# A change to a kernel

A Trainium2 kernel in raw Bass. Each change is traced through the code before it is run; then its result is given, and at the end why.

## The inputs

From the reference program:

~~~python
kernel_name = 'mk_seq_postln_d2_jaxref_r8_9a7290'
~~~

The reference program's inputs, by name, type and shape:

~~~text
L0_attn_hidden_states: float32 [8, 512, 128]
L0_attn_Wq: float32 [128, 1024]
L0_attn_Wk: float32 [128, 1024]
L0_attn_Wv: float32 [128, 1024]
L0_attn_Wo: float32 [1024, 128]
L0_attn_rel_bias_table: float32 [32, 16]
L0_ffn_gate_W: float32 [128, 8]
L0_ffn_gate_b: float32 [8]
L0_ffn_W1: float32 [8, 128, 256]
L0_ffn_b1: float32 [8, 256]
L0_ffn_W2: float32 [8, 256, 128]
L0_ffn_b2: float32 [8, 128]
L0_ffn_ln_gamma: float32 [128]
L0_ffn_ln_beta: float32 [128]
L1_attn_qkv_w: float32 [128, 384]
L1_attn_qkv_b: float32 [384]
L1_attn_qn_scale: float32 [8]
L1_attn_qn_bias: float32 [8]
L1_attn_kn_scale: float32 [8]
L1_attn_kn_bias: float32 [8]
L1_attn_ttt_gate: float32 [128, 512]
L1_attn_ttt_val: float32 [128, 512]
L1_attn_ttt_proj: float32 [512, 128]
L1_attn_proj_w: float32 [128, 128]
L1_attn_proj_b: float32 [128]
L1_ffn_norm_weight: float32 [128]
L1_ffn_router_weight: float32 [16, 128]
L1_ffn_router_bias: float32 [16]
L1_ffn_fc1_weight: float32 [16, 512, 128]
L1_ffn_fc1_bias: float32 [16, 512]
L1_ffn_fc2_weight: float32 [16, 128, 512]
L1_ffn_fc2_bias: float32 [16, 128]
~~~

## The kernel

This version passes the check below. Parts that the changes do not touch are left out, as marked.

~~~python
from contextlib import ExitStack
import math
import numpy as np
import concourse.bass as bass
from concourse import mybir
from concourse.alu_op_type import AluOpType as ALU
F32 = mybir.dt.float32
F32R = mybir.dt.float32r
BF16 = mybir.dt.bfloat16
I32 = mybir.dt.int32
U32 = mybir.dt.uint32
ACT = mybir.ActivationFunctionType
# ... lines 13 to 16 left out
N_TOK = BATCH * SEQ
TILES = N_TOK // P
CHUNKS = N_TOK // 512
# ... lines 20 to 32 left out
class Core:
# ... lines 34 to 37 left out
    def sem(self, name):
        self.n += 1
        self.semaphores.append(self.nc.alloc_semaphore(f"{name}_{self.n}"))
        return self.semaphores[-1]
# ... lines 42 to 51 left out
def prepare(core, ins, keep):
# ... lines 53 to 57 left out
    keep["x_in"] = x_in = core.sem("x_in")
    with ExitStack() as st:
# ... lines 60 to 65 left out
        b_in, zeroed, line_done, line_copied, line_out, w_hi_ready = (core.sem(n) for n in names)
        w_in = [core.sem(f"w_in{i}") for i in range(3)]
# ... lines 68 to 105 left out
def attention(core, ins, keep):
# ... lines 107 to 116 left out
    with ExitStack() as st:
# ... lines 118 to 132 left out
        (score_done, scored, inv_ready, turn_done, turned_hi, turned_lo, ctx_done, ctx_ready,
         val_done, val_hi, val_lo, qk_done, qk_hi, qk_lo, x_turned, x_hi, x_lo, sum_done, scaled_ready, added) = (core.sem(n) for n in names)
        exp_done = [core.sem(f"exp_done{a}") for a in range(2)]
        bias_in, wo_in = [core.sem(f"bias_in{i}") for i in range(HEADS // 2)], core.sem("wo_in")
# ... lines 137 to 144 left out
        def _(sp):
            for h in range(HEADS):
                src = bass.AP(bias_line.tensor, h * 2 * SEQ, [[1, P], [1, BIAS_W]])
# ... lines 148 to 423 left out
class Norms:
    GROUPS, G = 4, TILES // 4
    def __init__(self, core, st, scales=1, ends=None):
# ... lines 427 to 432 left out
        (self.eps_ready, self.seen, self.summed, self.parted, self.pooled, self.squared, self.var_ready, self.rooted,
         self.inv_ready, self.shift_ready) = (core.sem("norm_" + n) for n in (
# ... lines 435 to 486 left out
def gates_0(core, ins, keep):
# ... lines 488 to 490 left out
    with ExitStack() as st:
# ... lines 492 to 496 left out
        did, exp_done, rank_ready, b1_turned = (core.sem(n) for n in ("did", "exp_done", "rank_ready", "b1_turned"))
# ... lines 498 to 538 left out
def places_0(core, keep):
    nc = core.nc
    hot, top, source, expert, home = (keep[k] for k in ("hot", "top", "source", "expert", "home"))
    R, K = 2, SLOT_TILES
    with ExitStack() as st:
        ones, before = core.sb(st, "ones", [P, P]), core.sb(st, "before", [P, P])
# ... lines 545 to 560 left out
        ones_ready, const_ready, counted, did, low_ready, sq_ready, in_lane_ready, what_ready, looked_up, paired, pair_out = (core.sem(n) for n in names)
# ... lines 562 to 609 left out
        def _(dve):
# ... lines 611 to 656 left out
            then(dve.tensor_copy(home[:, :], place[:, 1, :]))
# ... lines 658 to 661 left out
def experts_0(core, keep, i):
# ... lines 663 to 669 left out
    with ExitStack() as st:
# ... lines 671 to 677 left out
        (x_turned, x_ready, own_ready, h_done, hT_by_act, hT_by_dve, y_done, y_ready, row_ready) = (core.sem(n) for n in names)
        gathered, sent = [core.sem(f"gathered{j}") for j in range(X_RING)], [core.sem(f"sent{j}") for j in range(ROW_RING)]
# ... lines 680 to 688 left out
        def _(pool):
            if i == 0:
                pool.wait_ge(keep["x_out"], 64)
            for n in range(SLOT_TILES):
# ... lines 693 to 695 left out
                pool.indirect_dma_start(out=xg[r][:, :], out_offset=None, in_=table,
                                        in_offset=bass.IndirectOffsetOnAxis(ap=source[:, i, n:n + 1], axis=0)).then_inc(gathered[r], 16)
        @block.tensor
        def _(pe):
# ... lines 700 to 713 left out
            def second_layer(m, e):
# ... lines 715 to 718 left out
                for f in range(F):
                    mm = pe.matmul(y_ps[m % 2][:, 0:D], hT[m % 2][:, f, :], w2[:, bass.ds(F * e + f, 1), :].rearrange("p a d -> p (a d)"),
# ... lines 721 to 734 left out
        def _(act):
            four = None
            def copy_own(n):
# ... lines 738 to 743 left out
                act.copy(own[n % W_RING][:, :], flat(w1[:, bass.ds(four[n % 4], 1), :])).then_inc(own_ready, 1)
# ... lines 745 to 754 left out
            for n in range(STEPS):
                if live(n):
                    act.wait_ge(x_turned, n + 1)
                    if n >= 2:
                        act.wait_ge(h_done, n - 1)
                    act.copy(xgT[n % 2][:, :], x_ps[n % 2][:, 0:P]).then_inc(x_ready, 1)
                if live(n - 1):
                    hidden(n - 1)
                if live(n + 2):
                    copy_own(n + 2)
        @block.vector
        def _(dve):
            def hidden(m):
                dve.wait_ge(h_done, m + 1)
                if m >= 2:
                    dve.wait_ge(y_done, m - 1)
                dve.tensor_scalar(hT[m % 2][:, 1, :], h_ps[m % 2][1][:, 0:P], own[m % W_RING][:, H_0 + 1:H_0 + 2], 0.0,
                                  ALU.add, ALU.max).then_inc(hT_by_dve, 1)
            def add_row(m, e):
                rows, r = xg[m % X_RING], m % ROW_RING
                x_row, weight = rows[:, X_AT:X_AT + D], rows[:, WEIGHT_AT:WEIGHT_AT + 1]
                dve.wait_ge(y_done, m + 1)
                dve.tensor_tensor(y[m % 2][:, :], y_ps[m % 2][:, 0:D], flat(b2[:, bass.ds(e, 1), :]), ALU.add).then_inc(y_ready, 1)
                dve.wait_ge(y_ready, m + 1)
                if m >= ROW_RING:
                    dve.wait_ge(sent[r], 16 * (m // ROW_RING))
                if i == 0:
                    dve.scalar_tensor_tensor(row[r][:, 0:D], y[m % 2][:, :], 0.5, x_row, ALU.mult, ALU.add)
                    dve.tensor_copy(row[r][:, 2 * D:], rows[:, WEIGHT_AT + 1:])
                dve.scalar_tensor_tensor(row[r][:, SUM_AT:SUM_AT + D], y[m % 2][:, :], weight, x_row, ALU.mult, ALU.add).then_inc(row_ready, 1)
            if i == 0:
                dve.wait_ge(keep["w_in"], 80)
            for n in range(1, STEPS):
                if live(n - 1):
                    hidden(n - 1)
                if live(n - 2):
                    if (n - 2) % 4 == 0:
                        four = experts_of(dve, n - 2)
                    add_row(n - 2, four[(n - 2) % 4])
        @block.sync
        def _(sp):
            for m in range(SLOT_TILES):
                r = m % ROW_RING
                sp.wait_ge(row_ready, m + 1)
                sp.dma_start(result.rearrange("(j p) w -> p j w", p=P)[:, m, :], row[r][:, :]).then_inc(sent[r], 16)
            for r in range(ROW_RING):
                sp.wait_ge(sent[r], 16 * (SLOT_TILES // ROW_RING))
TTT_HEADS, HD = 16, 8
HID = 512
HC = HID // P
def home_ttt(core, st, keep):
    keep["gate"], keep["val"], keep["projT"] = (core.sb(st, n, [P, HID]) for n in ("gate", "valw", "projT"))
    keep["proj"] = core.sb(st, "proj", [P, HC, D])
    keep["v"] = core.sb(st, "v", [P, TILES, D])
    keep["ones"], keep["shift_columns"] = core.sb(st, "ones", [P, P]), core.sb(st, "shift_columns", [P, 2])
    keep["shift"] = core.sb(st, "shift", [P, 2 * D])
    keep["k_parts"] = keep["q_parts"] = [core.sb(st, f"turned_{half}", [P, N_TOK], F32R) for half in ("hi", "lo")]
def finish_and_project(core, ins, keep, gamma, beta):
    nc = core.nc
    x, ident, qk, v, ones, turned = (keep[k] for k in ("x", "ident", "qk", "v", "ones", "k_parts"))
    ALL_W, ALL_B, V_AT, HEADS_2 = 5 * D, 8 * D, 4 * D, 2 * TTT_HEADS
    with ExitStack() as st:
        f = core.sb(st, "f", [P, TILES, D])
        inner, outer = Norms(core, st), Norms(core, st)
        w, b = core.sb(st, "w_all", [P, ALL_W]), core.sb(st, "b_all", [2, ALL_B])
        b_hi, b_parts, halves = core.sb(st, "b_hi", [2, ALL_B], F32R), core.sb(st, "b_parts", [2, ALL_B], F32R), core.sb(st, "halves", [2, 1])
        ones_r = core.sb(st, "ones_r", [2, P], F32R)
        small = core.sb(st, "small", [P, 4, HD])
        scale, shift = core.sb(st, "scale", [P, 2 * D]), keep["shift"]
        tiny = core.sb(st, "tiny", [P, 1])
        xT = [core.sb(st, f"xT{i}", [P, 512]) for i in range(2)]
        sq = [core.sb(st, f"sq{i}", [P, 2, 2 * D]) for i in range(2)]
        length, inv = core.sb(st, "length", [P, TILES, HEADS_2]), core.sb(st, "inv", [P, TILES, HEADS_2])
        bank = lambda name: core.ps(st, name, [P, 512])
        x_ps, k_ps, qk_ps, v_ps = bank("x_ps"), bank("k_ps"), [bank(f"qk_ps{i}") for i in range(4)], [bank(f"v_ps{i}") for i in range(2)]
        G, GROUPS = inner.G, inner.GROUPS
        columns_of = keep["shift_columns"]
        names = ("w_in", "b_in", "small_in", "rest_in", "ones_ready", "laid", "w_ready", "b_done", "plus_ready", "by_inner", "shaped", "summed", "by_outer",
                 "x_turned", "xT_ready", "qk_done", "v_done", "v_copied", "squared", "measured", "rooted", "raised", "inv_ready", "unit",
                 "k_turned", "k_hi", "k_lo", "consts_turned", "proj_copied", "columns_ready")
        (w_in, b_in, small_in, rest_in, ones_ready, laid, w_ready, b_done, plus_ready, by_inner, shaped, summed, by_outer,
         x_turned, xT_ready, qk_done, v_done, v_copied, squared, measured, rooted, raised, inv_ready, unit,
         k_turned, k_hi, k_lo, consts_turned, proj_copied, columns_ready) = (core.sem(n) for n in names)
        fetched = [core.sem(f"fetched{c}") for c in range(CHUNKS)]
        block = st.enter_context(nc.Block())
        of = inner.of
        along = lambda row, n: row.unsqueeze(1).to_broadcast([P, n, D])
        columns = lambda c: slice(512 * c, 512 * (c + 1))
        @block.sync
        def _(sp):
            for i, name in enumerate(("qn_scale", "qn_bias", "kn_scale", "kn_bias")):
                sp.dma_start(small[:, i, :], ins["L1_attn_" + name].partition_broadcast(P)).then_inc(small_in, 16)
            for at, frm, to in ((0, 0, 2 * D), (V_AT, 2 * D, 3 * D)):
                sp.dma_start(w[:, at:at + to - frm], ins["L1_attn_qkv_w"][:, frm:to]).then_inc(w_in, 16)
            sp.dma_start(b[:, 0:2 * D], ins["L1_attn_qkv_b"][0:2 * D].partition_broadcast(2)).then_inc(b_in, 16)
            for i in range(4):
                sp.dma_start(b[:, V_AT + i * D:V_AT + (i + 1) * D], ins["L1_attn_qkv_b"][2 * D:3 * D].partition_broadcast(2)).then_inc(b_in, 16)
            sp.dma_start(keep["proj"][:, :, :], ins["L1_attn_ttt_proj"].rearrange("(c p) d -> p c d", p=P)).then_inc(rest_in, 16)
            sp.dma_start(keep["gate"][:, :], ins["L1_attn_ttt_gate"]).then_inc(rest_in, 16)
            sp.dma_start(keep["val"][:, :], ins["L1_attn_ttt_val"]).then_inc(rest_in, 16)
# ... lines 855 to 862 stand in the diff
            outer.constants(pool)
            fetch(0)
            pool.memset(tiny[:, :], 1e-6).then_inc(ones_ready, 1)
            pool.memset(ones[:, :], 1.0).then_inc(ones_ready, 1)
            pool.iota(halves[:, :], pattern=[[0, 1]], base=0, channel_multiplier=-1, allow_small_or_imprecise_dtypes=True).then_inc(ones_ready, 1)
            pool.wait_ge(small_in, 64)
            for i, wide in enumerate((scale, shift, scale, shift)):
                half = wide[:, (i // 2) * D:(i // 2 + 1) * D].rearrange("p (h d) -> p h d", d=HD)
                pool.tensor_copy(half, small[:, i, :].unsqueeze(1).to_broadcast([P, TTT_HEADS, HD])).then_inc(laid, 1)
            for g in range(1, GROUPS):
                fetch(g)
            pool.wait_ge(k_lo, CHUNKS)
        @block.tensor
        def _(pe):
            def turn_x(c):
                pe.wait_ge(by_outer, 4 * (c + 1))
                if c >= 1:
                    pe.wait_ge(xT_ready, c)
                for j in range(4):
                    mm = pe.transpose(x_ps[:, j * P:(j + 1) * P], x[:, 4 * c + j, :], ident[:, :])
                mm.then_inc(x_turned, 1)
            def project(p):
                c, pair = p // 2, (2 * p, 2 * p + 1)
                of_tile = lambda t: slice(t % 4 * P, (t % 4 + 1) * P)
                for t in pair:
                    if t >= 4:
                        pe.wait_ge(unit, t - 3)
                    pe.matmul(qk_ps[t % 4][:, :], ones_r[:, :], b_parts[:, 0:V_AT], start=True, stop=False)
                if p % 2 == 0:
                    if c >= 2:
                        pe.wait_ge(v_copied, c - 1)
                    pe.matmul(v_ps[c % 2][:, :], ones_r[:, :], b_parts[:, V_AT:], start=True, stop=False, skip_group_check=True)
                    pe.wait_ge(xT_ready, c + 1)
                for t in pair:
                    pe.matmul(qk_ps[t % 4][:, :], xT[c % 2][:, of_tile(t)], w[:, 0:V_AT], start=False, stop=True).then_inc(qk_done, 1)
                for t in pair:
                    mm = pe.matmul(v_ps[c % 2][:, of_tile(t)], xT[c % 2][:, of_tile(t)], w[:, V_AT:], start=False, stop=True, skip_group_check=True)
                if p % 2:
                    mm.then_inc(v_done, 1)
            def turn_k(c):
                pe.wait_ge(unit, 4 * (c + 1))
                if c >= 1:
                    pe.wait_ge(k_lo, c)
                for j in range(4):
                    mm = pe.transpose(k_ps[:, j * P:(j + 1) * P], qk[:, 4 * c + j, D:2 * D], ident[:, :])
                mm.then_inc(k_turned, 1)
            pe.wait_ge(rest_in, 48)
            for c in range(HC):
                pe.transpose(k_ps[:, c * P:(c + 1) * P], keep["proj"][:, c, :], ident[:, :])
            pe.wait_ge(laid, 4)
            for i in range(2):
                mm = pe.transpose(x_ps[:, i * P:(i + 1) * P], shift[:, i * D:(i + 1) * D], ident[:, :])
            mm.then_inc(consts_turned, 1)
            pe.wait_ge(columns_ready, 2)
            pe.wait_ge(proj_copied, 1)
            pe.wait_ge(w_ready, 1)
            pe.wait_ge(b_done, 4)
            pe.wait_ge(shaped, 1)
            keep_busy(pe, qk_ps[3], ident, 30)
            for g in range(GROUPS):
                turn_x(2 * g)
                project(4 * g)
                if g >= 1:
                    turn_k(2 * g - 1)
                turn_x(2 * g + 1)
                project(4 * g + 1)
                project(4 * g + 2)
                turn_k(2 * g)
                project(4 * g + 3)
            turn_k(CHUNKS - 1)
        @block.scalar
        def _(act):
            def inside(g, half):
                act.wait_ge(inner.shift_ready, g + 1)
                for t in range(G * g + 4 * half, G * g + 4 * half + 4):
                    inner.apply(act, f, t).then_inc(by_inner, 1)
            def outside(g, half):
                act.wait_ge(outer.shift_ready, g + 1)
                for t in range(G * g + 4 * half, G * g + 4 * half + 4):
                    act.activation(x[:, t, :], f[:, t, :], ACT.Identity, bias=outer.shift[:, t:t + 1], scale=outer.inv[:, 0, t:t + 1]).then_inc(by_outer, 1)
            def copy_x(c):
                act.wait_ge(x_turned, c + 1)
                if c >= 2:
                    act.wait_ge(qk_done, 4 * (c - 1))
                    act.wait_ge(v_done, c - 1)
                act.copy(xT[c % 2][:, :], x_ps[:, :]).then_inc(xT_ready, 1)
            def squares(p):
                if p >= 2:
                    act.wait_ge(measured, p - 1)
                for t in (2 * p, 2 * p + 1):
                    act.wait_ge(qk_done, t + 1)
                    act.activation(sq[p % 2][:, t % 2, :], qk_ps[t % 4][:, 0:2 * D], ACT.Square).then_inc(squared, 1)
            def root(p):
                act.wait_ge(measured, p + 1)
                mine = length[:, 2 * p:2 * p + 2, :]
                act.activation(mine, mine, ACT.Sqrt).then_inc(rooted, 1)
                act.wait_ge(rooted, p + 1)
                act.activation(mine, mine, ACT.Identity, bias=tiny[:, 0:1]).then_inc(raised, 1)
            def copy_v(c):
                act.wait_ge(v_done, c + 1)
                act.copy(flat(v[:, 4 * c:4 * c + 4, :]), v_ps[c % 2][:, :]).then_inc(v_copied, 1)
            def copy_k(c):
                act.wait_ge(k_turned, c + 1)
                act.activation(turned[0][:, columns(c)], k_ps[:, :], ACT.Identity, bias=columns_of[:, 1:2]).then_inc(k_hi, 1)
            inner.warm_up(act)
            act.wait_ge(outer.eps_ready, 2)
            act.wait_ge(ones_ready, 3)
            act.copy(ones_r[:, :], ones[0:2, :]).then_inc(b_done, 1)
            act.wait_ge(b_done, 2)
            act.copy(b_hi[:, :], b[:, :]).then_inc(b_done, 1)
            act.wait_ge(consts_turned, 1)
            for i in range(2):
                act.copy(columns_of[:, i:i + 1], x_ps[:, i * P:i * P + 1]).then_inc(columns_ready, 1)
            act.wait_ge(columns_ready, 2)
            for s in range(GROUPS + 1):
                g, p = s - 1, 4 * (s - 1)
                normal, projected = s < GROUPS, s >= 1
                if normal:
                    inner.root(act, s)
                if g >= 1:
                    root(p - 1)
                if projected:
                    squares(p)
                if g >= 1:
                    copy_v(2 * g - 1)
                    copy_k(2 * g - 1)
                if projected:
                    copy_x(2 * g + 1)
                if normal:
                    inside(s, 0)
                if projected:
                    root(p)
                    squares(p + 1)
                if normal:
                    inside(s, 1)
                if projected:
                    root(p + 1)
                    copy_v(2 * g)
                    squares(p + 2)
                if normal:
                    outer.root(act, s)
                if projected:
                    copy_k(2 * g)
                if normal:
                    outside(s, 0)
                if projected:
                    root(p + 2)
                    squares(p + 3)
                if normal:
                    copy_x(2 * s)
                    outside(s, 1)
            root(4 * GROUPS - 1)
            copy_v(CHUNKS - 1)
            copy_k(CHUNKS - 1)
        @block.vector
        def _(dve):
            def see_inner(c):
                dve.wait_ge(fetched[c], 64)
                for t in range(4 * c, 4 * c + 4):
                    dve.bn_stats(inner.raw[:, t, :], f[:, t, :]).then_inc(inner.seen, 1)
            def spread(norms, g):
                for k in range(5):
                    norms.moments(dve, g, k)
            def settle(norms, g):
                norms.moments(dve, g, 6)
                norms.moments(dve, g, 7)
            def shape(c):
                mine = f[:, 4 * c:4 * c + 4, :]
                dve.wait_ge(by_inner, 4 * (c + 1))
                dve.tensor_tensor(mine, mine, along(gamma[:, :], 4), ALU.mult).then_inc(shaped, 1)
                dve.wait_ge(shaped, c + 1)
                dve.wait_ge(plus_ready, c // 2 + 1)
                dve.tensor_tensor(mine, mine, x[:, 4 * c:4 * c + 4, :], ALU.add).then_inc(summed, 1)
            def see_outer(c):
                dve.wait_ge(summed, c + 1)
                for t in range(4 * c, 4 * c + 4):
                    dve.bn_stats(outer.raw[:, t, :], f[:, t, :]).then_inc(outer.seen, 1)
            def measure(p):
                dve.wait_ge(squared, 2 * p + 2)
                dve.tensor_reduce(length[:, 2 * p:2 * p + 2, :], sq[p % 2][:, :, :].rearrange("p t (h d) -> p t h d", d=HD), AX.X, ALU.add).then_inc(measured, 1)
            def divide(p):
                dve.wait_ge(raised, p + 1)
                dve.reciprocal(inv[:, 2 * p:2 * p + 2, :], length[:, 2 * p:2 * p + 2, :]).then_inc(inv_ready, 1)
                dve.wait_ge(inv_ready, p + 1)
                for t in (2 * p, 2 * p + 1):
                    by_head = lambda a: a.rearrange("p (h d) -> p h d", d=HD)
                    dve.tensor_tensor(by_head(qk[:, t, :]), by_head(qk_ps[t % 4][:, 2 * D:4 * D]),
                                      inv[:, t, :].unsqueeze(2).to_broadcast([P, HEADS_2, HD]), ALU.mult).then_inc(unit, 1)
            def rest_of_k(c):
                dve.wait_ge(k_hi, c + 1)
                dve.scalar_tensor_tensor(turned[1][:, columns(c)], k_ps[:, :], columns_of[:, 1:2], turned[0][:, columns(c)].bitcast(F32),
                                         ALU.add, ALU.subtract).then_inc(k_lo, 1)
            for g in range(GROUPS):
                dve.tensor_tensor(x[:, of(g), :], x[:, of(g), :], along(beta[:, :], G), ALU.add).then_inc(plus_ready, 1)
            see_inner(0)
            dve.wait_ge(laid, 4)
            dve.wait_ge(b_in, 80)
            dve.tensor_tensor(b[:, 2 * D:V_AT], b[:, 0:2 * D], scale[0:2, :], ALU.mult).then_inc(b_done, 1)
            for s in range(GROUPS + 1):
                g, p = s - 1, 4 * (s - 1)
                normal, projected = s < GROUPS, s >= 1
                if normal:
                    if s >= 1:
                        see_inner(2 * s)
                    see_inner(2 * s + 1)
                    spread(inner, s)
                if g >= 1:
                    divide(p - 1)
                if normal:
                    settle(inner, s)
                if s == 0:
                    dve.wait_ge(w_in, 32)
                    dve.tensor_tensor(w[:, 2 * D:V_AT], w[:, 0:2 * D], scale[:, :], ALU.mult).then_inc(w_ready, 1)
                    dve.wait_ge(b_done, 3)
                    dve.scalar_tensor_tensor(b_parts[:, :], b_hi[:, :].bitcast(F32), halves[:, 0:1], b[:, :], ALU.mult, ALU.add).then_inc(b_done, 1)
                    dve.wait_ge(consts_turned, 1)
                    dve.tensor_copy(keep["projT"][:, :], k_ps[:, :]).then_inc(proj_copied, 1)
                if projected:
                    measure(p)
                if g >= 1:
                    rest_of_k(2 * g - 1)
                if projected:
                    divide(p)
                if normal:
                    shape(2 * s)
                if projected:
                    measure(p + 1)
                if normal:
                    see_outer(2 * s)
                    shape(2 * s + 1)
                if projected:
                    divide(p + 1)
                if normal:
                    see_outer(2 * s + 1)
                    spread(outer, s)
                if projected:
                    measure(p + 2)
                if normal:
                    settle(outer, s)
                if projected:
                    rest_of_k(2 * g)
# ... lines 1104 to 1106 left out
            rest_of_k(CHUNKS - 1)
def enter_ffn_0(core, ins, keep, gamma, beta):
# ... lines 1109 to 1112 left out
    with ExitStack() as st:
# ... lines 1114 to 1117 left out
        by_act, by_dve, turn_done, even_copied, odd_copied = (core.sem(n) for n in ("by_act", "by_dve", "turn_done", "even_copied", "odd_copied"))
# ... lines 1119 to 1144 left out
        def _(dve):
# ... lines 1146 to 1161 left out
            for c in range(2 * (LAST - 2) + 3, CHUNKS, 2):
                copy_odd(c)
        @block.scalar
        def _(act):
# ... lines 1166 to 1178 left out
            for c in range(2 * (LAST - 1), CHUNKS, 2):
                copy_even(c)
        @block.tensor
        def _(pe):
# ... lines 1183 to 1203 left out
            for c in range(4, CHUNKS):
                logits(c - 4)
                turn(c)
            for c in range(CHUNKS - 4, CHUNKS):
                logits(c)
def ffn_0(core, ins, keep):
# ... lines 1210 to 1213 left out
    with ExitStack() as st:
# ... lines 1215 to 1217 left out
        keep["b1_rows"], keep["b1_in"] = core.sb(st, "b1_rows", [E_0 * H_0 // P, P]), core.sem("b1_in")
        keep["source"] = core.sb(st, "source", [P, 2, SLOT_TILES], U32)
        keep["expert"], keep["home"] = core.sb(st, "expert", [P, 2, SLOT_TILES], I32), core.sb(st, "home", [P, TILES], U32)
        gamma, beta = core.sb(st, "gamma", [P, D]), core.sb(st, "beta", [P, D])
        keep["w_in"], keep["x_out"] = w_in, x_out = core.sem("w_in"), core.sem("x_out")
        keep["gw"], keep["gb"], keep["g_in"] = gw, gb, g_in = core.sb(st, "gw", [P, E_0]), core.sb(st, "gb", [P, E_0]), core.sem("g_in")
# ... lines 1224 to 1235 left out
def ttt_grads(core, keep, grad_ps):
# ... lines 1237 to 1241 left out
    with ExitStack() as st:
# ... lines 1243 to 1254 left out
        (kT_staged, k_staged, u_done, v_done, sg_ready, v_copied, s_ready, h_ready, c_ready, slope_ready, w_ready,
         h_turned, hT_ready, pred_done, dp_ready, dp_turned, dpT_ready, dh_done, du_ready, dv_ready,
         dwp_done, dwg_done, dwv_done, dpT_hi, w_hi, w_lo) = (core.sem(n) for n in names)
# ... lines 1258 to 1262 left out
        def _(pool):
            def step(n, r):
                p = r % 2
                if live(n):
                    if again(n):
                        pool.wait_ge(v_done, n - 1)
                    for k in range(2):
                        pool.tensor_copy(kTs[p][k][:, :], kT[k][:, bass.ds(n * P, P)]).then_inc(kT_staged, 1)
                l = n - 2
                if live(l):
                    if again(l):
                        pool.wait_ge(dwv_done, l - 1)
                    pool.tensor_tensor(ks[p][:, :], qk[:, bass.ds(l, 1), D:2 * D].rearrange("p a d -> p (a d)"), keep["shift"][:, D:2 * D], ALU.add).then_inc(k_staged, 1)
# ... lines 1276 to 1363 left out
        def _(dve):
# ... lines 1365 to 1367 left out
            def step(n, r):
# ... lines 1369 to 1396 left out
                if live(m):
                    dve.wait_ge(pred_done, m + 1)
                    row = v[:, bass.ds(m, 1), :].rearrange("p a d -> p (a d)")
                    dve.tensor_tensor(dp[q][:, :], pred_ps[:, 0, :], row, ALU.subtract).then_inc(dp_ready, 1)
            run(dve, step)
def newton_schulz(core, keep, grad_ps):
# ... lines 1403 to 1408 left out
    with ExitStack() as st:
# ... lines 1410 to 1425 left out
        (copied, squared, totals, rooted, eps_done, inv_ready, turned, const_ready, updated,
         a_done, a_ready, t_ready, aa_done, b_ready, ba_done, ba_ready,
         a2_done, a2_ready, t2_ready, aa2_done, b2_ready, g_done, g_ready,
         x_done, xT_done, x_ready, xT_ready) = (core.sem(n) for n in names)
# ... lines 1430 to 1562 left out
def output_and_route(core, ins, keep):
# ... lines 1564 to 1566 left out
    with ExitStack() as st:
# ... lines 1568 to 1578 left out
        wide = core.sb(st, "wide", [E_1, CHUNKS, SEQ])
# ... lines 1580 to 1587 left out
        (p_in, fused, fuse_copied, biased, w_hi, w_lo, u_done, sg_ready, s_ready, h_ready, o_done, added,
         r_in, w_in, rw_turned, rw_copied, by_act, ratio_ready, row_ready, turn_done, xT_ready, logits_done,
         wide_done, wide_ready, spread_out, did, exp_done, q_turned, q_hi, q_lo, by_dve) = (core.sem(n) for n in names)
        block = st.enter_context(nc.Block())
        G, LAST = norms.G, CHUNKS - 1
        PAIRED = 3
        through = lambda n: n < CHUNKS
        out_of = lambda n: 1 <= n <= CHUNKS
        chunk = lambda c: 0 <= c < CHUNKS
# ... lines 1597 to 1601 left out
        def _(sp):
# ... lines 1603 to 1607 left out
            for c in range(CHUNKS):
                sp.wait_ge(wide_ready, c + 1)
                sp.dma_start(by_expert[c * E_1:(c + 1) * E_1, :], wide[:, c, :]).then_inc(spread_out, 16)
            sp.wait_ge(spread_out, 16 * CHUNKS)
# ... lines 1612 to 1617 left out
        def _(pe):
# ... lines 1619 to 1645 left out
            def turn(c):
# ... lines 1647 to 1649 left out
                else:
                    pe.wait_ge(q_lo, CHUNKS)
# ... lines 1652 to 1659 left out
            def turn_back(c):
# ... lines 1661 to 1663 left out
                if c == CHUNKS - 1:
# ... lines 1665 to 1674 left out
            for n in range(CHUNKS):
# ... lines 1676 to 1711 left out
        def _(act):
# ... lines 1713 to 1739 left out
            for n in range(CHUNKS):
# ... lines 1741 to 1779 left out
        def _(dve):
# ... lines 1781 to 1826 left out
            for n in range(CHUNKS):
# ... lines 1828 to 1874 left out
def choose_1(core, ins, keep):
# ... lines 1876 to 1878 left out
    with ExitStack() as st:
        i32 = lambda name, shape: core.sb(st, name, shape, I32)
        diff, same, before = i32("diff", [P, P]), core.sb(st, "same", [P, P]), core.sb(st, "before", [P, P])
# ... lines 1882 to 1887 left out
        consts, same_ready, counted, summed, did = (core.sem(n) for n in ("consts", "same_ready", "counted", "summed", "did"))
# ... lines 1889 to 1891 left out
        zeroed, b1_in, b_turned = (core.sem(n) for n in ("zeroed", "b1_in", "b_turned"))
# ... lines 1893 to 1962 left out
        before_ready, sel_did, offs_done, turned, digits_ready = (core.sem(n) for n in ("before_ready", "sel_did", "offs_done", "turned", "digits_ready"))
        ones_ready = core.sem("ones_ready")
# ... lines 1965 to 2027 left out
        tables, h_ready, l_ready, weighed, part_done, slots_done, masks = (core.sem(n) for n in (
# ... lines 2029 to 2092 left out
def experts_1(core, ins, keep):
# ... lines 2094 to 2097 left out
    with ExitStack() as st:
# ... lines 2099 to 2108 left out
        (pads, w_turned, w1_ready, w2_ready, gate_ready, x_turned, x_ready, h_done, h_ready,
         y_done, y_biased, y_ready, g_ready, scattered) = (core.sem(n) for n in names)
        gathered = [core.sem(f"gathered{i}") for i in range(RING)]
# ... lines 2112 to 2122 left out
        def _(pool):
            def gather(n):
# ... lines 2125 to 2128 left out
                for a in range(HALVES):
                    k = HALVES * n + a
                    pool.indirect_dma_start(out=xe[r][:, a, :], out_offset=None, in_=rows_dram,
                                            in_offset=bass.IndirectOffsetOnAxis(ap=slots[:, k:k + 1], axis=0)).then_inc(gathered[r], 16)
            def scatter(m):
# ... lines 2134 to 2140 left out
                for a in range(HALVES):
                    k = HALVES * m + a
                    pool.indirect_dma_start(out=acc_dram, out_offset=bass.IndirectOffsetOnAxis(ap=slots[:, k:k + 1], axis=0),
                                            in_=y[m % RING][:, a, :], in_offset=None, compute_op=ALU.add).then_inc(scattered, 16)
# ... lines 2145 to 2257 left out
def combine_1(core, keep, out):
    nc = core.nc
    x, acc_dram = keep["x"], keep["acc_dram"]
    with ExitStack() as st:
# ... lines 2262 to 2266 left out
        acc_in = [core.sem(f"acc_in{g}") for g in range(GROUPS)]
        whole, cinv_ready, added, by_act, by_dve, out_sent = (core.sem(n) for n in ("whole", "cinv_ready", "added", "by_act", "by_dve", "out_sent"))
# ... lines 2269 to 2316 left out
def ffn_1(core, ins, keep, out):
# ... lines 2318 to 2320 left out
    with ExitStack() as st:
# ... lines 2322 to 2324 left out
        for name in ("rows_out", "acc_cleared", "b2_in", "b_ready"):
            keep[name] = core.sem(name)
        keep["w_in"] = [core.sem(f"w_in{i}") for i in range(W_RING)]
# ... lines 2328 to 2331 left out
    core = Core(nc)
    with ExitStack() as st:
        keep = {
            "x": core.sb(st, "x", [P, TILES, D]),
            "ident": core.sb(st, "ident", [P, P]),
            "bias_line": nc.dram_tensor("bias_line", [HEADS, 2 * SEQ], F32, kind="Internal").ap(),
        }
# ... lines 2339 to 2369 left out
~~~

## The check

Each version is built for the chip and then run in the instruction-level simulator with its race detector on. The run must end, and the outputs must be finite and agree with the reference within bounds. A version can fail by a data race, a semaphore race, a deadlock, NaN or inf, wrong values, a read of memory that it has not written, or a refusal by the build. The simulator fills memory that was never written with NaN and refuses most reads of bytes that still belong to an earlier tile. The race detector takes semaphore waits and drains, with what follows from them, as order. Queue order serves between TensorE's matmuls and transposes, except in the row-tile case below; on another engine it does not order a compute instruction's write after an earlier compute instruction's read, whatever the distance. It also counts as data races, when nothing orders them, two engines on one PSUM bank and 32-partition quadrant, reads included; two matmuls from different row tiles of one tiling mode into one bank and quadrant; and two Pool instructions in which different Q7 cores both read or both write the same 16 partitions, the cores being counted from each operand's start partition. A wait on an engine's compute instruction covers its earlier compute instructions. Most reads of SBUF or PSUM bytes last written under another tensor's name are refused, padding included.

## Change 1, to the kernel above

~~~diff
--- before.py
+++ after.py
@@ -855,8 +855,12 @@
             sp.wait_ge(rest_in, 48)
         @block.gpsimd
         def _(pool):
+            def landed(t):
+                return fetched[t // 4], 16 * (t % 4 + 1)
             def fetch(g):
                 for t in range(g * G, (g + 1) * G):
+                    if g >= 1:
+                        pool.wait_ge(*landed(t - 2))
                     pool.indirect_dma_start(out=f[:, t, :], out_offset=None, in_=keep["last_rows"],
                                             in_offset=bass.IndirectOffsetOnAxis(ap=keep["home"][:, t:t + 1], axis=0)).then_inc(fetched[t // 4], 16)
             inner.constants(pool)
~~~

### Trace

1. There is one hunk, in `finish_and_project`, on the Pool queue.
 - `landed(t)` is new. It returns the pair `fetched[t // 4], 16 * (t % 4 + 1)`.
 - In `fetch(g)`, for `g >= 1`, `pool.wait_ge(*landed(t - 2))` now stands before each gather.
 - The semaphores touched are `fetched[c]`. The gathers, their target `f[:, t, :]`, their offsets `keep["home"][:, t:t + 1]` and their increments of 16 are unaltered.

2. Constants. `Norms.G = TILES // 4` and `GROUPS = 4`. The TensorE loop runs `turn_x(2 * g)` and `turn_x(2 * g + 1)` for four groups and ends with `turn_k(CHUNKS - 1)`, so CHUNKS is 8, TILES is 32 and G is 8. Each `fetched[c]` gets four increments of 16, from tiles 4c to 4c+3, for a total of 64.

3. Names and legality. `landed` reads `fetched`, made by `fetched = [core.sem(f"fetched{c}") for c in range(CHUNKS)]` before the block. The largest index is (31 - 2) // 4 = 7, inside the list. A semaphore wait on Pool is a form already in use (`pool.wait_ge(small_in, 64)`). No operand, shape or memory is added, so the build meets nothing new.

4. Can the new waits block for ever? At tile t the wait concerns tiles up to t - 2.
 - t = 8: `fetched[1] >= 48`; tiles 4 to 7 were issued in `fetch(0)`, so the value reaches 64.
 - t = 10: `fetched[2] >= 16`; tiles 8 and 9 are issued by then.
 - t = 17: `landed(15)` gives `fetched[3] >= 64`; tiles 12 to 15 are issued.
 - t = 31: `landed(29)` gives `fetched[7] >= 32`; tiles 28, 29 and 30 are issued.
 Every threshold is at or below what has been issued, and the gathers wait for no consumer. No cycle forms.

5. Data consumers. `see_inner(c)` does `dve.wait_ge(fetched[c], 64)`, the full total, before `dve.bn_stats(inner.raw[:, t, :], f[:, t, :])`. All four gathers must then have landed. The new waits only delay issue, so the bytes of `f` and the values computed from them stay as before.

6. Which increments can satisfy each new wait? The question is whether a threshold below 64 names one set of DMAs.
 - t = 8: wait `fetched[1] >= 48`. Tiles 4, 5, 6 and 7 were all issued in `fetch(0)`, with no wait on `fetched` between them. A value of 48 may come from 4, 5, 6, or from 4, 5, 7, or from partial counts of all four.
 - t = 9: wait `fetched[1] >= 64`, the total; only the complete set meets it.
 - t = 10: wait `fetched[2] >= 16`. Tiles 8 and 9 are both in flight, since tile 9 waited only on `fetched[1]`. Either one, or a mix, reaches 16.
 - t = 11: wait `fetched[2] >= 32`, with 8, 9 and 10 issued. Tile 8 or 9 may be incomplete, for the preceding wait of 16 pinned neither.
 - t = 12: wait `fetched[2] >= 48`, with 8 to 11 issued; again ambiguous.
 - t = 30: wait `fetched[7] >= 16`, with 28 and 29 issued; the same shape on the last trip.

7. Does the single Pool queue order those completions? The Trainium skill's DMA page states that DMAs through one engine or queue are not ordered in completion, and that a DMA's 16 is made of separate +1 writes by engines that finish independently. It warns of exactly this arithmetic: with two DMAs in flight sharing one semaphore, a wait for the earlier one's count can pass on the later one's early increments. Issue order on Pool therefore gives no completion order.

8. Does anything between `fetch(0)` and t = 8 settle tiles 4 to 7? Between them stand the two memsets, the iota, `pool.wait_ge(small_in, 64)` and the `laid` copies. `small_in` counts SP loads, not gathers, and nothing there waits on `fetched[1]`. The ambiguity at t = 8 stands, and those at t = 10, 11 and 12 have no intervening instruction but these waits.

9. Weighing. Data stays protected by the waits for 64, and no block or build fault was found. The partial-count waits can be met by different increments on the program's structure alone, beginning with `fetched[1] >= 48` at t = 8. That is the description of a semaphore race, and the forecast is that the detector reports it there or at t = 10. The remaining doubt is whether the detector takes gathers on one Pool queue as completing in order.

Verdict before the run: it fails with a semaphore race (chance of passing: 10 in 100).

### Result

The version failed with a semaphore race.

~~~text
SemaphoreRace: Pool (I-21292) waits for semaphore $227 fetched1_422 >= 48, which can be met by Pool (I-21272) (incremented it to 16), Pool (I-21275) (incremented it to 32), Pool (I-21278) (incremented it to 48) and also by Pool (I-21275) (incremented it to 32), Pool (I-21278) (incremented it to 48), Pool (I-21281) (incremented it to 64): on hardware the wait may pass after either.
~~~

## Trying a fix

Step 6 of the trace found this fault, at t = 8: Pool's wait for fetched1_422 >= 48 can be met by I-21272, I-21275 and I-21278, or by I-21275, I-21278 and I-21281, four gathers in flight on one semaphore. Step 6's later partial waits share it.

~~~diff
--- before.py
+++ after.py
@@ -837,4 +837,8 @@
          k_turned, k_hi, k_lo, consts_turned, proj_copied, columns_ready) = (core.sem(n) for n in names)
         fetched = [core.sem(f"fetched{c}") for c in range(CHUNKS)]
+        def landed(t):
+            if t < G:
+                return fetched[t // 4], 64
+            return fetched[2 * (t // G) + t % 2], 16 * (t % G // 2 + 1)
         block = st.enter_context(nc.Block())
         of = inner.of
@@ -856,6 +860,4 @@
         @block.gpsimd
         def _(pool):
-            def landed(t):
-                return fetched[t // 4], 16 * (t % 4 + 1)
             def fetch(g):
                 for t in range(g * G, (g + 1) * G):
@@ -863,5 +865,5 @@
                         pool.wait_ge(*landed(t - 2))
                     pool.indirect_dma_start(out=f[:, t, :], out_offset=None, in_=keep["last_rows"],
-                                            in_offset=bass.IndirectOffsetOnAxis(ap=keep["home"][:, t:t + 1], axis=0)).then_inc(fetched[t // 4], 16)
+                                            in_offset=bass.IndirectOffsetOnAxis(ap=keep["home"][:, t:t + 1], axis=0)).then_inc(landed(t)[0], 16)
             inner.constants(pool)
             outer.constants(pool)
@@ -1022,5 +1024,6 @@
         def _(dve):
             def see_inner(c):
-                dve.wait_ge(fetched[c], 64)
+                for t in (4 * c + 2, 4 * c + 3):
+                    dve.wait_ge(*landed(t))
                 for t in range(4 * c, 4 * c + 4):
                     dve.bn_stats(inner.raw[:, t, :], f[:, t, :]).then_inc(inner.seen, 1)
~~~

Tiles 0 to 7 are awaited only by totals of 64. From tile 8 on, each parity of a group has its own semaphore, and gather t is issued after t - 2 landed, so every count names one set; DVE's 32 is followed by increments ordered after it. No semaphore is added, and each still ends at 64. Tile 8 also waits for tile 7. The remaining risk is a left-out use of `fetched` or a hidden second fault. Chance of passing: 92 in 100.

The patched version passed the check.

The run confirms the patch, though not on a chip: no race is left, and no second fault showed. It cures the fault and keeps the pacing of two gathers from tile 9 on. It gives up one overlap, tile 8 beside tile 7. The forecast's "DVE's 32 is followed by increments ordered after it" is wrong if it means DVE's wait: they are ordered after the increments counted, which suffices.

## Why change 1 failed

The rule that decides is the message's own: a wait for a count must not be satisfiable by a different set of increments that lacks one of those it counts. Before the change, `fetched[c]` was waited on only at its total of 64, which one set alone can give.

On a chip the wait could pass with another set landed, but the printed code takes no data on its strength: it only throttles the next gathers, which write other tiles of `f`, and `see_inner` still waited for 64. So only the checker objects to this use (not run on a chip).

The trace in hindsight. Steps 6 and 7 decided it, and they hold. One small falsehood is in step 8: the waits at t = 10, 11 and 12 "have no intervening instruction but these waits", whereas a gather also stands between each of them; the ambiguity is unaffected. The result settles step 9's doubt: the detector does not take gathers on one Pool queue as completing in order. The further ambiguous waits that step 6 lists, t = 10, 11, 12 and 30, are not named in the message. In the patched version partial counts remain, but each names one set, since, from the third gather on each of the semaphores of tiles 8 to 31 as from the second, a gather is issued only after the one before it on that semaphore has landed.

To carry over. When a wait is added on a semaphore that several DMAs in flight increment, check that each increment the wait does not count is ordered after the wait or after the increments that the wait counts; otherwise the count names no particular DMA, even when one queue issued them in order. A wait for the final total leaves no such increment.
